# Per-block output-gate signalling, and x projections issued ahead of the bias in PSUM accumulation

A Trainium2 kernel in raw Bass, reviewed for correctness before it was run.

## The reference

~~~python
import numpy as np
import jax
import jax.numpy as jnp
def _softmax(x, axis=-1):
    return jax.nn.softmax(x, axis=axis)
def _gelu(x):
    return jax.nn.gelu(x, approximate=True)
def _silu(x):
    return jax.nn.silu(x)
def _sigmoid(x):
    return jax.nn.sigmoid(x)
def _layernorm(x, axis=-1, eps=1e-05):
    m = jnp.mean(x, axis=axis, keepdims=True)
    v = jnp.var(x, axis=axis, keepdims=True)
    return (x - m) / jnp.sqrt(v + eps)
def _scatter_add(tgt, idx, src, axis=0):
    return tgt.at[idx].add(src)
def _segment_sum(src, seg, n):
    return jax.ops.segment_sum(src, seg, n)
kernel_name = 'mk_cond_resid_d1_seqx_r4_a0b8fd'
def setup_inputs(seed: int=0):
    np.random.seed(seed)
    _w = jnp.asarray
    def _rec_inputs():
        import jax
        import jax.numpy as jnp
        _rk = jax.random.key(seed)
        x = -0.000125 + 0.9999 * jax.random.normal(jax.random.fold_in(_rk, 1), (32, 256, 256), jnp.float32)
        _lenS = 256 - jax.random.randint(jax.random.fold_in(_rk, 7), (32,), 0, max(1, 256 // 4) + 1, jnp.int32)
        _lenS2 = 256 - jax.random.randint(jax.random.fold_in(_rk, 8), (32,), 0, max(1, 256 // 4) + 1, jnp.int32)
        cond_1024 = -0.00493535 + 1.00056 * jax.random.normal(jax.random.fold_in(_rk, 11), (32, 256), jnp.float32)
        return (x, cond_1024)
    x, cond_1024 = _rec_inputs()
    def _L0_cond_setup():
        import jax, jax.numpy as jnp
        import numpy as np
        import math
        N, T, D, H = (64, 128, 256, 256)
        key = jax.random.key(seed)
        k1, k2, k3, k4 = jax.random.split(key, 4)
        x = jax.random.normal(k1, (N, T, D), dtype=jnp.float32)
        h0 = jax.random.normal(k2, (N, H), dtype=jnp.float32)
        Wx = jax.random.normal(k3, (D, 4 * H), dtype=jnp.float32) / math.sqrt(D)
        Wh = jax.random.normal(k4, (H, 4 * H), dtype=jnp.float32) / math.sqrt(H)
        b = jnp.zeros((4 * H,), dtype=jnp.float32)
        return {'x': x, 'h0': h0, 'Wx': Wx, 'Wh': Wh, 'b': b}
    _L0_cond_all = _L0_cond_setup()
    _L0_cond_in = {k: v for k, v in _L0_cond_all.items() if k in ('Wx', 'Wh', 'b')}
    del _L0_cond_all
    return {'x': x, 'cond_1024': cond_1024, 'L0_cond_Wx': _L0_cond_in['Wx'], 'L0_cond_Wh': _L0_cond_in['Wh'], 'L0_cond_b': _L0_cond_in['b']}
def reference(x, cond_1024, L0_cond_Wx, L0_cond_Wh, L0_cond_b):
    import jax
    import jax.numpy as jnp
    def _L0_cond_ref(x, h0, Wx, Wh, b):
        import jax, jax.numpy as jnp
        import numpy as np
        import math
        N, T, D, H = (64, 128, 256, 256)
        Hdim = h0.shape[1]
        xW = jnp.einsum('ntd,dg->ntg', x, Wx) + b
        def step(carry, xw_t):
            prev_h, prev_c = carry
            a = xw_t + prev_h @ Wh
            i = jax.nn.sigmoid(a[:, :Hdim])
            f = jax.nn.sigmoid(a[:, Hdim:2 * Hdim])
            o = jax.nn.sigmoid(a[:, 2 * Hdim:3 * Hdim])
            g = jnp.tanh(a[:, 3 * Hdim:])
            next_c = f * prev_c + i * g
            next_h = o * jnp.tanh(next_c)
            return ((next_h, next_c), next_h)
        c0 = jnp.zeros_like(h0)
        _, hs = jax.lax.scan(step, (h0, c0), jnp.swapaxes(xW, 0, 1))
        return jnp.swapaxes(hs, 0, 1)
    x = x + _L0_cond_ref(x, cond_1024, L0_cond_Wx, L0_cond_Wh, L0_cond_b)
    return x
_drawn_inputs = setup_inputs
def setup_inputs(seed=0):
    import zlib
    import numpy as np
    out = dict(_drawn_inputs(seed))
    spreads = {'L0_cond_b': (0.0, 0.1)}
    factors = {'cond_1024': 4.679}
    for name, (base, spread) in spreads.items():
        noise = np.random.default_rng([zlib.crc32(name.encode()), seed]).standard_normal(out[name].shape)
        drawn = base * np.exp(spread * noise) if base else spread * noise
        out[name] = jnp.asarray(drawn.astype(out[name].dtype))
    for name, factor in factors.items():
        out[name] = (out[name] * factor).astype(out[name].dtype)
    return out
~~~

## The kernel before

This version passed the check below.

~~~python
from contextlib import ExitStack
import concourse.bass as bass
from concourse import mybir
F32 = mybir.dt.float32
F16 = mybir.dt.float16
BF16 = mybir.dt.bfloat16
F32R = mybir.dt.float32r
I32 = mybir.dt.int32
ACT = mybir.ActivationFunctionType
ALU = mybir.AluOpType
AX_X = mybir.AxisListType.X
P = 128
B, T, D = 32, 256, 256
H = 256
GATES = 4
QUADS = P // B
HS = H // QUADS
BLOCKS = H // P
HB = BLOCKS * B
CHUNK = 8
SLOTS = 2
ROUND = CHUNK * SLOTS
ROUNDS = T // ROUND
ACT_STEPS = 4 * ROUND
DMA = 16 * QUADS
GATE_I, GATE_F, GATE_O, GATE_G = range(GATES)
INNER = (GATE_G, GATE_I, GATE_F)
HALF = CHUNK // 2
H_SCALE = 2.0 ** 14
W_TOP = 2.0 ** 14
W_LEAST = 2.0 ** -20
EXPONENT = 0x7F800000
PARTS = 3
def lstm_residual(nc, x, cond, Wx, Wh, bias, out):
    ctx = ExitStack()
    with ctx:
        def sb(name, shape, dt=F32):
            return ctx.enter_context(nc.sbuf_tensor(name, shape, dt))
        def sem(name):
            return ctx.enter_context(nc.semaphore(name))
        wx_raw = sb("wx_raw", [P, BLOCKS, GATES * H])
        wh_raw = sb("wh_raw", [P, BLOCKS, GATES * H])
        wx_hi = sb("wx_hi", [P, BLOCKS, BLOCKS, GATES, P], F32R)
        wx_lo = sb("wx_lo", [P, BLOCKS, BLOCKS, GATES, P], F32R)
        wh_hi = sb("wh_hi", [P, BLOCKS, BLOCKS, GATES, P], F16)
        wh_lo = sb("wh_lo", [P, BLOCKS, BLOCKS, GATES, P], F16)
        w_max = sb("w_max", [P, 1])
        w_all_max = sb("w_all_max", [P, 1])
        w_clamped = sb("w_clamped", [P, 1])
        w_pow2 = sb("w_pow2", [P, 1])
        w_inv = sb("w_inv", [P, 1])
        w_scale = sb("w_scale", [P, 1])
        full_scale = sb("full_scale", [P, 1])
        un_scale = sb("un_scale", [P, 1])
        bias_raw = sb("bias_raw", [B, B])
        bias_scaled = sb("bias_scaled", [B, B])
        bias_rest = sb("bias_rest", [B, B])
        bias_cut = sb("bias_cut", [B, PARTS, B], BF16)
        bias_parts = sb("bias_parts", [P, BLOCKS, GATES, P], BF16)
        ones = sb("ones", [P, CHUNK * B], BF16)
        cond_sb = sb("cond_sb", [P, HS])
        cond_T = sb("cond_T", [P, HB])
        cond_scaled = sb("cond_scaled", [P, HB])
        cond_rest = sb("cond_rest", [P, HB])
        cond_parts = sb("cond_parts", [P, PARTS, HB], BF16)
        x_sb = sb("x_sb", [P, SLOTS, CHUNK, HS])
        xT = sb("xT", [P, SLOTS, CHUNK, BLOCKS, B])
        xT_hi = sb("xT_hi", [P, BLOCKS, CHUNK, B], F32R)
        xT_lo = sb("xT_lo", [P, BLOCKS, CHUNK, B], F32R)
        yT = sb("yT", [P, SLOTS, CHUNK, HB])
        y_sb = sb("y_sb", [P, SLOTS, CHUNK, HS])
        h_hi = sb("h_hi", [P, HB], F16)
        h_lo = sb("h_lo", [P, HB], F16)
        h_f32 = sb("h_f32", [P, HB])
        gc = sb("gc", [P, BLOCKS, 2, B])
        sig_if = sb("sig_if", [P, BLOCKS, 2, B])
        prod = sb("prod", [P, BLOCKS, 2, B])
        sig_o = sb("sig_o", [P, HB])
        tanh_c = sb("tanh_c", [P, HB])
        gates = [ctx.enter_context(nc.psum_tensor(f"gates{s}", [P, BLOCKS, GATES, CHUNK, B], F32))
                 for s in range(SLOTS)]
        s_wx = sem("wx_loaded")
        s_wh = sem("wh_loaded")
        s_bias = sem("bias_loaded")
        s_cond = sem("cond_loaded")
        s_x = [sem(f"x_loaded{s}") for s in range(SLOTS)]
        s_stored = [sem(f"y_stored{s}") for s in range(SLOTS)]
        s_wmax = sem("w_max_ready")
        s_all_max = sem("w_all_max_ready")
        s_scale = sem("scale_steps")
        s_wxhi = sem("wx_hi_ready")
        s_wxlo = sem("wx_lo_ready")
        s_whi = sem("wh_hi_ready")
        s_wlo = sem("wh_lo_ready")
        s_const = sem("constants_ready")
        s_bstep = sem("bias_split_steps")
        s_bcut = sem("bias_cut")
        s_bparts = sem("bias_parts_in_rows")
        s_cstep = sem("cond_split_steps")
        s_cparts = sem("cond_parts_ready")
        s_czero = sem("c_zeroed")
        s_xT = sem("xT_ready")
        s_xhi = sem("xT_hi_ready")
        s_xlo = sem("xT_lo_ready")
        s_pg = [sem(f"g{m}_in_psum") for m in range(BLOCKS)]
        s_pif = [sem(f"if{m}_in_psum") for m in range(BLOCKS)]
        s_po = sem("o_in_psum")
        s_sig_if = [sem(f"sig_if{m}_ready") for m in range(BLOCKS)]
        s_sig_o = sem("sig_o_ready")
        s_tanh_g = sem("tanh_g_ready")
        s_tanh_c = [sem(f"tanh_c{m}_ready") for m in range(BLOCKS)]
        s_prod = [sem(f"prod{m}_ready") for m in range(BLOCKS)]
        s_c = [sem(f"c{m}_ready") for m in range(BLOCKS)]
        s_hi = [sem(f"h_hi{m}_ready") for m in range(BLOCKS)]
        s_h = [sem(f"h_f32_{m}_ready") for m in range(BLOCKS)]
        s_lo = [sem(f"h_lo{m}_ready") for m in range(BLOCKS)]
        s_yT = sem("yT_ready")
        s_y = sem("y_ready")
        block = ctx.enter_context(nc.Block())
        def quad(q):
            return slice(B * q, B * q + B)
        def hid(q):
            return slice(HS * q, HS * q + HS)
        def by_block(raw, m):
            return raw.rearrange("p (gq m r) -> p m gq r", m=BLOCKS, r=B)[:, m]
        def packed(tile):
            return tile.rearrange("p g (q r) -> p (g q) r", r=B)
        @block.sync
        def _(sp):
            def load_x(t0, slot):
                for q in range(QUADS):
                    sp.dma_start(x_sb[quad(q), slot], x[:, bass.ds(t0, CHUNK), hid(q)]).then_inc(s_x[slot], 16)
            def store_y(t0, slot):
                for q in range(QUADS):
                    sp.dma_start(out[:, bass.ds(t0, CHUNK), hid(q)], y_sb[quad(q), slot]).then_inc(s_stored[slot], 16)
            for q in range(0, QUADS, 2):
                sp.dma_start(wh_raw[quad(q)], Wh[hid(q), :].rearrange("(k r) n -> r k n", k=BLOCKS)).then_inc(s_wh, 16)
            load_x(0, 0)
            for q in range(QUADS):
                sp.dma_start(cond_sb[quad(q), :], cond[:, hid(q)]).then_inc(s_cond, 16)
            for q in range(0, QUADS, 2):
                sp.dma_start(wx_raw[quad(q)], Wx[hid(q), :].rearrange("(k r) n -> r k n", k=BLOCKS)).then_inc(s_wx, 16)
            load_x(CHUNK, 1)
            with sp.Fori(0, ROUNDS - 1) as turn:
                t0 = turn * ROUND
                for slot in range(SLOTS):
                    sp.wait_ge(s_xT, (turn * SLOTS + slot + 1) * BLOCKS)
                    load_x(t0 + ROUND + CHUNK * slot, slot)
                    sp.wait_ge(s_y, (turn * SLOTS + slot + 1) * 2)
                    store_y(t0 + CHUNK * slot, slot)
            for slot in range(SLOTS):
                sp.wait_ge(s_y, ((ROUNDS - 1) * SLOTS + slot + 1) * 2)
                store_y(T - ROUND + CHUNK * slot, slot)
            for slot in range(SLOTS):
                sp.wait_ge(s_stored[slot], DMA * ROUNDS)
        @block.gpsimd
        def _(pool):
            nc.gpsimd.memset(bias_parts[:].bitcast(I32), 0).then_inc(s_const, 1)
            nc.gpsimd.memset(ones[:, :], 1.0).then_inc(s_const, 1)
            pool.wait_ge(s_wmax, 1)
            nc.gpsimd.partition_all_reduce(w_all_max[:, :], w_max[:, :], P, bass.bass_isa.ReduceOp.max).then_inc(s_all_max, 1)
            pool.wait_ge(s_bias, 16 * BLOCKS)
            pool.wait_ge(s_scale, 6)
            nc.gpsimd.tensor_scalar(bias_scaled[:, :], bias_raw[:, :], full_scale[0:B, 0:1], None, ALU.mult).then_inc(s_bstep, 1)
            pool.wait_ge(s_bstep, 1)
            nc.gpsimd.tensor_copy(bias_cut[:, 0], bias_scaled[:, :]).then_inc(s_bstep, 1)
            pool.wait_ge(s_bstep, 2)
            nc.gpsimd.tensor_tensor(bias_rest[:, :], bias_scaled[:, :], bias_cut[:, 0], ALU.subtract).then_inc(s_bstep, 1)
            pool.wait_ge(s_bstep, 3)
            nc.gpsimd.tensor_copy(bias_cut[:, 1], bias_rest[:, :]).then_inc(s_bstep, 1)
            pool.wait_ge(s_bstep, 4)
            nc.gpsimd.tensor_tensor(bias_cut[:, 2], bias_rest[:, :], bias_cut[:, 1], ALU.subtract).then_inc(s_bcut, 1)
        @block.scalar
        def _(act):
            for q in range(1, QUADS, 2):
                act.dma_start(wh_raw[quad(q)], Wh[hid(q), :].rearrange("(k r) n -> r k n", k=BLOCKS)).then_inc(s_wh, 16)
            for m in range(BLOCKS):
                rows = GATES * QUADS
                act.dma_start(bias_raw[rows * m:rows * (m + 1), :],
                              bias.rearrange("(gq m r) -> m gq r", m=BLOCKS, r=B)[m]).then_inc(s_bias, 16)
            for q in range(1, QUADS, 2):
                act.dma_start(wx_raw[quad(q)], Wx[hid(q), :].rearrange("(k r) n -> r k n", k=BLOCKS)).then_inc(s_wx, 16)
            def cut_x(slot, chunk, k):
                act.wait_ge(s_xT, chunk * BLOCKS + k + 1)
                nc.scalar.activation(xT_hi[:, k], xT[:, slot, :, k, :], ACT.Copy).then_inc(s_xhi, 1)
            act.wait_ge(s_scale, 6)
            act.wait_ge(s_wx, DMA)
            for k in range(BLOCKS):
                for m in range(BLOCKS):
                    nc.scalar.activation(packed(wx_hi[:, k, m]), by_block(wx_raw[:, k], m), ACT.Copy,
                                         scale=full_scale[:, 0:1]).then_inc(s_wxhi, 1)
            for k in range(BLOCKS):
                for m in range(BLOCKS):
                    nc.scalar.activation(packed(wh_hi[:, k, m]), by_block(wh_raw[:, k], m), ACT.Copy,
                                         scale=w_scale[:, 0:1]).then_inc(s_whi, 1)
                cut_x(0, 0, k)
            act.wait_ge(s_const, 2)
            act.wait_ge(s_bcut, 1)
            for part in range(PARTS):
                act.dma_start(bias_parts[B * part:B * part + 1].rearrange("p m g n -> p (m g n)"),
                              bias_cut[:, part]).then_inc(s_bparts, 16)
            unscale = act.alloc_register("unscale")
            act.reg_load(unscale, un_scale[0:1, 0:1].bitcast(I32))
            def step(turn, s):
                t, slot, col = turn * ACT_STEPS + s, s % ROUND // CHUNK, s % CHUNK
                for m in range(BLOCKS):
                    act.wait_ge(s_pg[m], t + 1)
                    nc.scalar.activation(gc[:, m, 0, :], gates[slot][:, m, GATE_G, col, :], ACT.Tanh,
                                         scale=unscale).then_inc(s_tanh_g, 1)
                    act.wait_ge(s_pif[m], t + 1)
                    nc.scalar.activation(sig_if[:, m], gates[slot][:, m, GATE_I:GATE_F + 1, col, :], ACT.Sigmoid,
                                         scale=unscale).then_inc(s_sig_if[m], 1)
                act.wait_ge(s_po, t + 1)
                nc.scalar.activation(sig_o[:, :].rearrange("p (m b) -> p m b", b=B), gates[slot][:, :, GATE_O, col, :],
                                     ACT.Sigmoid, scale=unscale).then_inc(s_sig_o, 1)
                for m in range(BLOCKS):
                    act.wait_ge(s_c[m], t + 1)
                    nc.scalar.activation(tanh_c[:, quad(m)], gc[:, m, 1, :], ACT.Tanh).then_inc(s_tanh_c[m], 1)
            def steps(turn, count, last=False):
                for s in range(count):
                    step(turn, s)
                    if s % CHUNK < BLOCKS and not (last and s >= count - CHUNK):
                        cut_x(1 - s % ROUND // CHUNK, turn * (ACT_STEPS // CHUNK) + s // CHUNK + 1, s % CHUNK)
            with act.Fori(0, T // ACT_STEPS - 1) as turn:
                steps(turn, ACT_STEPS)
            steps(T // ACT_STEPS - 1, ACT_STEPS, last=True)
        @block.tensor
        def _(pe):
            def add_bias(slot, g, m):
                nc.tensor.matmul(gates[slot][:, m, g], bias_parts[:, m, g], ones[:, :].rearrange("p (s b) -> p s b", b=B),
                                 start=(g in (GATE_I, GATE_O)), stop=False, skip_group_check=True)
            def project(slot, g, m, k, weights, inputs):
                nc.tensor.matmul(gates[slot][:, m, g], weights[:, k, m, g], inputs[:, k],
                                 start=False, stop=False, skip_group_check=True)
            CHUNK_WORK = [("bias", g, m, 0) for g in range(GATES) for m in range(BLOCKS)]
            CHUNK_WORK += [(kind, g, m, k) for k in range(BLOCKS) for kind in ("hi", "cross")
                           for g in range(GATES) for m in range(BLOCKS)]
            CHUNK_WORK += [("lo", g, m, k) for k in range(BLOCKS) for g in range(GATES) for m in range(BLOCKS)]
            STEP_WORK = -(-len(CHUNK_WORK) // CHUNK)
            FILL = 1
            def chunk_work(slot, chunk, col, first, end):
                for at in range(STEP_WORK * col + first, min(STEP_WORK * col + end, len(CHUNK_WORK))):
                    kind, g, m, k = CHUNK_WORK[at]
                    begins = g == 0 and m == 0
                    if kind == "bias":
                        add_bias(slot, g, m)
                    elif kind == "hi":
                        if begins:
                            pe.wait_ge(s_xhi, chunk * BLOCKS + k + 1)
                        project(slot, g, m, k, wx_hi, xT_hi)
                    elif kind == "cross":
                        project(slot, g, m, k, wx_lo, xT_hi)
                    else:
                        if begins:
                            pe.wait_ge(s_xlo, chunk * BLOCKS + k + 1)
                        project(slot, g, m, k, wx_hi, xT_lo)
            def accumulate(slot, col, g, m, k, weights, state):
                return nc.tensor.matmul(gates[slot][:, m, g, col], weights[:, k, m, g], state[:, quad(k)],
                                        start=False, stop=False, skip_group_check=True)
            def leading(slot, col, k, m, which):
                for g in which:
                    accumulate(slot, col, g, m, k, wh_hi, h_hi)
                    accumulate(slot, col, g, m, k, wh_lo, h_hi)
            def finish(slot, col, m):
                accumulate(slot, col, GATE_G, m, 1, wh_hi, h_lo).then_inc(s_pg[m], 1)
                accumulate(slot, col, GATE_I, m, 1, wh_hi, h_lo)
                accumulate(slot, col, GATE_F, m, 1, wh_hi, h_lo).then_inc(s_pif[m], 1)
            def step(turn, s, last=False):
                t, slot, col = turn * ROUND + s, s // CHUNK, s % CHUNK
                pe.wait_ge(s_hi[0], t)
                leading(slot, col, 0, 0, INNER)
                leading(slot, col, 0, 1, INNER)
                pe.wait_ge(s_hi[1], t)
                leading(slot, col, 1, 0, INNER)
                pe.wait_ge(s_lo[0], t)
                for m in range(BLOCKS):
                    for g in INNER:
                        accumulate(slot, col, g, m, 0, wh_hi, h_lo)
                pe.wait_ge(s_lo[1], t)
                finish(slot, col, 0)
                leading(slot, col, 1, 1, INNER)
                finish(slot, col, 1)
                ahead = not (last and slot == SLOTS - 1)
                for m in range(BLOCKS):
                    if ahead and m < FILL:
                        chunk_work(1 - slot, turn * SLOTS + slot + 1, col, m, m + 1)
                    pe.wait_ge(s_tanh_g, t * BLOCKS + m + 1)
                    for k in range(BLOCKS):
                        leading(slot, col, k, m, (GATE_O,))
                        done = accumulate(slot, col, GATE_O, m, k, wh_hi, h_lo)
                done.then_inc(s_po, 1)
                if ahead:
                    chunk_work(1 - slot, turn * SLOTS + slot + 1, col, FILL, STEP_WORK)
            pe.wait_ge(s_wxhi, BLOCKS * BLOCKS)
            pe.wait_ge(s_wxlo, BLOCKS * BLOCKS)
            pe.wait_ge(s_bparts, 16 * PARTS)
            chunk_work(0, 0, 0, 0, len(CHUNK_WORK))
            pe.wait_ge(s_cparts, PARTS)
            pe.wait_ge(s_whi, BLOCKS * BLOCKS)
            pe.wait_ge(s_wlo, BLOCKS * BLOCKS)
            for m, g, done in [(m, g, d) for m in range(BLOCKS)
                               for g, d in ((GATE_G, s_pg[m]), (GATE_I, None), (GATE_F, s_pif[m]))] \
                    + [(0, GATE_O, None), (1, GATE_O, s_po)]:
                if g == GATE_O:
                    pe.wait_ge(s_tanh_g, m + 1)
                for k in range(BLOCKS):
                    for part in range(PARTS):
                        accumulate(0, 0, g, m, k, wh_hi, cond_parts[:, part])
                        end = accumulate(0, 0, g, m, k, wh_lo, cond_parts[:, part])
                if done is not None:
                    end.then_inc(done, 1)
            chunk_work(1, 1, 0, 0, STEP_WORK)
            for s in range(1, ROUND):
                step(0, s)
            with pe.Fori(1, ROUNDS - 1) as turn:
                for s in range(ROUND):
                    step(turn, s)
            for s in range(ROUND):
                step(ROUNDS - 1, s, last=True)
        @block.vector
        def _(dve):
            def transpose_x(slot, loads, k):
                if k == 0:
                    dve.wait_ge(s_x[slot], DMA * loads)
                nc.vector.transpose(xT[:, slot, :, k, :], x_sb[:, slot, :, quad(k)]).then_inc(s_xT, 1)
            def rest_x(slot, chunk, k):
                dve.wait_ge(s_xhi, chunk * BLOCKS + k + 1)
                nc.vector.tensor_tensor(xT_lo[:, k], xT[:, slot, :, k, :], xT_hi[:, k].bitcast(F32),
                                        ALU.subtract).then_inc(s_xlo, 1)
            def residual(t, s):
                slot, col = s // CHUNK, s % CHUNK
                dve.wait_ge(s_h[1], t + 1)
                nc.vector.scalar_tensor_tensor(yT[:, slot, col], h_f32[:, :], 1.0 / H_SCALE,
                                               xT[:, slot, col].rearrange("p k b -> p (k b)"),
                                               ALU.mult, ALU.add).then_inc(s_yT, 1)
            def transpose_y(slot, half):
                steps = slice(HALF * half, HALF * half + HALF)
                nc.vector.transpose(y_sb[:, slot, steps].rearrange("p t c -> p (t c)"),
                                    yT[:, slot, steps].rearrange("p t c -> p (t c)")).then_inc(s_y, 1)
            def wait_stored(turn, slot):
                if isinstance(turn, int) and turn == 0:
                    return
                dve.wait_ge(s_stored[slot], turn * DMA)
            def background(turn, s, first, last):
                t, slot, col = turn * ROUND + s, s // CHUNK, s % CHUNK
                chunk = turn * SLOTS + slot
                if not (last and slot == SLOTS - 1):
                    if col < BLOCKS:
                        if col == 0 and not (first and s == 0):
                            dve.wait_ge(s_yT, t)
                        transpose_x(1 - slot, turn + 1 + slot, col)
                    elif col < 2 * BLOCKS:
                        rest_x(1 - slot, chunk + 1, col - BLOCKS)
                if 4 <= col < 6 and not (first and slot == 0):
                    if col == 4:
                        wait_stored(turn - 1 if slot == 0 else turn, 1 - slot)
                    transpose_y(1 - slot, col - 4)
            def step(turn, s, first=False, last=False):
                t = turn * ROUND + s
                if not (first and s == 0):
                    residual(t - 1, (s - 1) % ROUND)
                background(turn, s, first, last)
                for m in range(BLOCKS):
                    dve.wait_ge(s_sig_if[m], t + 1)
                    nc.vector.tensor_tensor(prod[:, m], sig_if[:, m], gc[:, m], ALU.mult).then_inc(s_prod[m], 1)
                    dve.wait_ge(s_prod[m], t + 1)
                    nc.vector.tensor_tensor(gc[:, m, 1], prod[:, m, 0], prod[:, m, 1], ALU.add).then_inc(s_c[m], 1)
                def h_part(dst, m, done):
                    nc.vector.scalar_tensor_tensor(dst[:, quad(m)], sig_o[:, quad(m)], H_SCALE, tanh_c[:, quad(m)],
                                                   ALU.mult, ALU.mult).then_inc(done[m], 1)
                def h_rest(m):
                    dve.wait_ge(s_h[m], t + 1)
                    nc.vector.tensor_tensor(h_lo[:, quad(m)], h_f32[:, quad(m)], h_hi[:, quad(m)],
                                            ALU.subtract).then_inc(s_lo[m], 1)
                dve.wait_ge(s_tanh_c[0], t + 1)
                h_part(h_hi, 0, s_hi)
                h_part(h_f32, 0, s_h)
                dve.wait_ge(s_tanh_c[1], t + 1)
                h_part(h_hi, 1, s_hi)
                h_rest(0)
                h_part(h_f32, 1, s_h)
                h_rest(1)
            nc.vector.memset(gc[:, :, :, :], 0.0).then_inc(s_czero, 1)
            dve.wait_ge(s_wh, DMA)
            nc.vector.tensor_reduce(w_max[:, :], wh_raw[:, :, :].rearrange("p k n -> p (k n)"), AX_X, ALU.max,
                                    apply_absolute_value=True).then_inc(s_wmax, 1)
            transpose_x(0, 1, 0)
            transpose_x(0, 1, 1)
            dve.wait_ge(s_cond, DMA)
            nc.vector.transpose(cond_T[:, :], cond_sb[:, :]).then_inc(s_cstep, 1)
            dve.wait_ge(s_cstep, 1)
            nc.vector.tensor_scalar(cond_scaled[:, :], cond_T[:, :], H_SCALE, None, ALU.mult).then_inc(s_cstep, 1)
            dve.wait_ge(s_cstep, 2)
            nc.vector.tensor_copy(cond_parts[:, 0], cond_scaled[:, :]).then_inc(s_cparts, 1)
            dve.wait_ge(s_cparts, 1)
            nc.vector.tensor_tensor(cond_rest[:, :], cond_scaled[:, :], cond_parts[:, 0], ALU.subtract).then_inc(s_cstep, 1)
            dve.wait_ge(s_cstep, 3)
            nc.vector.tensor_copy(cond_parts[:, 1], cond_rest[:, :]).then_inc(s_cparts, 1)
            dve.wait_ge(s_cparts, 2)
            nc.vector.tensor_tensor(cond_parts[:, 2], cond_rest[:, :], cond_parts[:, 1], ALU.subtract).then_inc(s_cparts, 1)
            dve.wait_ge(s_all_max, 1)
            nc.vector.tensor_scalar(w_clamped[:, :], w_all_max[:, :], W_LEAST, None, ALU.max).then_inc(s_scale, 1)
            dve.wait_ge(s_scale, 1)
            nc.vector.tensor_scalar(w_pow2[:, :].bitcast(I32), w_clamped[:, :].bitcast(I32), EXPONENT, None,
                                    ALU.bitwise_and).then_inc(s_scale, 1)
            dve.wait_ge(s_scale, 2)
            nc.vector.reciprocal(w_inv[:, :], w_pow2[:, :]).then_inc(s_scale, 1)
            nc.vector.tensor_scalar(un_scale[:, :], w_pow2[:, :], 1.0 / (W_TOP * H_SCALE), None, ALU.mult).then_inc(s_scale, 1)
            dve.wait_ge(s_scale, 4)
            nc.vector.tensor_scalar(full_scale[:, :], w_inv[:, :], W_TOP * H_SCALE, None, ALU.mult).then_inc(s_scale, 1)
            nc.vector.tensor_scalar(w_scale[:, :], w_inv[:, :], W_TOP, None, ALU.mult).then_inc(s_scale, 1)
            dve.wait_ge(s_scale, 6)
            for k in range(BLOCKS):
                for m in range(BLOCKS):
                    dve.wait_ge(s_wxhi, k * BLOCKS + m + 1)
                    nc.vector.scalar_tensor_tensor(packed(wx_lo[:, k, m]), by_block(wx_raw[:, k], m), full_scale[:, 0:1],
                                                   packed(wx_hi[:, k, m]).bitcast(F32), ALU.mult, ALU.subtract).then_inc(s_wxlo, 1)
            for k in range(BLOCKS):
                for m in range(BLOCKS):
                    dve.wait_ge(s_whi, k * BLOCKS + m + 1)
                    nc.vector.scalar_tensor_tensor(packed(wh_lo[:, k, m]), by_block(wh_raw[:, k], m), w_scale[:, 0:1],
                                                   packed(wh_hi[:, k, m]), ALU.mult, ALU.subtract).then_inc(s_wlo, 1)
                rest_x(0, 0, k)
            dve.wait_ge(s_czero, 1)
            for s in range(ROUND):
                step(0, s, first=True)
            with dve.Fori(1, ROUNDS - 1) as turn:
                for s in range(ROUND):
                    step(turn, s)
            for s in range(ROUND):
                step(ROUNDS - 1, s, last=True)
            residual(T - 1, ROUND - 1)
            wait_stored(ROUNDS - 1, SLOTS - 1)
            dve.wait_ge(s_yT, T)
            for half in range(2):
                transpose_y(SLOTS - 1, half)
_INS = ["x", "cond_1024", "L0_cond_Wx", "L0_cond_Wh", "L0_cond_b"]
def kernel(**inputs):
    import numpy as _np
    import concourse.bacc as _bacc
    from concourse import mybir as _mybir
    from concourse.bass_utils import run_bass_kernel_spmd as _run
    nc = _bacc.Bacc("TRN2", target_bir_lowering=False, num_devices=1)
    arrays, args = {}, []
    for name in _INS:
        a = _np.ascontiguousarray(inputs[name])
        arrays[f"in_{name}"] = a
        args.append(nc.dram_tensor(f"in_{name}", a.shape, _mybir.dt.from_np(a.dtype), kind="ExternalInput").ap())
    shape = arrays["in_x"].shape
    args.append(nc.dram_tensor("out_y", shape, _mybir.dt.from_np(arrays["in_x"].dtype), kind="ExternalOutput").ap())
    lstm_residual(nc, *args)
    r = _run(nc, [arrays], core_ids=[0])
    return r.results[0]["out_y"]
~~~

## The change

The change shortens the serial path of each LSTM step. The output gate gets one semaphore per hidden block, so ScalarE can run sigmoid(o) and tanh(c) of block 0 while TensorE still accumulates the output gate of block 1. The x projections of the next chunk now open each PSUM bank, and the bias matmuls follow one region per step, filling the time in which TensorE waits for tanh(g). VectorE makes both fp32 copies of h before it computes the low-order remainders.

~~~diff
--- before.py
+++ after.py
@@ -103,9 +103,9 @@
         s_xhi = sem("xT_hi_ready")
         s_xlo = sem("xT_lo_ready")
         s_pg = [sem(f"g{m}_in_psum") for m in range(BLOCKS)]
         s_pif = [sem(f"if{m}_in_psum") for m in range(BLOCKS)]
-        s_po = sem("o_in_psum")
+        s_po = [sem(f"o{m}_in_psum") for m in range(BLOCKS)]
         s_sig_if = [sem(f"sig_if{m}_ready") for m in range(BLOCKS)]
         s_sig_o = sem("sig_o_ready")
         s_tanh_g = sem("tanh_g_ready")
         s_tanh_c = [sem(f"tanh_c{m}_ready") for m in range(BLOCKS)]
@@ -209,12 +209,12 @@
                                          scale=unscale).then_inc(s_tanh_g, 1)
                     act.wait_ge(s_pif[m], t + 1)
                     nc.scalar.activation(sig_if[:, m], gates[slot][:, m, GATE_I:GATE_F + 1, col, :], ACT.Sigmoid,
                                          scale=unscale).then_inc(s_sig_if[m], 1)
-                act.wait_ge(s_po, t + 1)
-                nc.scalar.activation(sig_o[:, :].rearrange("p (m b) -> p m b", b=B), gates[slot][:, :, GATE_O, col, :],
-                                     ACT.Sigmoid, scale=unscale).then_inc(s_sig_o, 1)
-                for m in range(BLOCKS):
+                for m in range(BLOCKS):
+                    act.wait_ge(s_po[m], t + 1)
+                    nc.scalar.activation(sig_o[:, quad(m)], gates[slot][:, m, GATE_O, col, :], ACT.Sigmoid,
+                                         scale=unscale).then_inc(s_sig_o, 1)
                     act.wait_ge(s_c[m], t + 1)
                     nc.scalar.activation(tanh_c[:, quad(m)], gc[:, m, 1, :], ACT.Tanh).then_inc(s_tanh_c[m], 1)
             def steps(turn, count, last=False):
                 for s in range(count):
@@ -225,36 +225,26 @@
                 steps(turn, ACT_STEPS)
             steps(T // ACT_STEPS - 1, ACT_STEPS, last=True)
         @block.tensor
         def _(pe):
-            def add_bias(slot, g, m):
-                nc.tensor.matmul(gates[slot][:, m, g], bias_parts[:, m, g], ones[:, :].rearrange("p (s b) -> p s b", b=B),
-                                 start=(g in (GATE_I, GATE_O)), stop=False, skip_group_check=True)
-            def project(slot, g, m, k, weights, inputs):
-                nc.tensor.matmul(gates[slot][:, m, g], weights[:, k, m, g], inputs[:, k],
-                                 start=False, stop=False, skip_group_check=True)
-            CHUNK_WORK = [("bias", g, m, 0) for g in range(GATES) for m in range(BLOCKS)]
-            CHUNK_WORK += [(kind, g, m, k) for k in range(BLOCKS) for kind in ("hi", "cross")
-                           for g in range(GATES) for m in range(BLOCKS)]
-            CHUNK_WORK += [("lo", g, m, k) for k in range(BLOCKS) for g in range(GATES) for m in range(BLOCKS)]
-            STEP_WORK = -(-len(CHUNK_WORK) // CHUNK)
-            FILL = 1
-            def chunk_work(slot, chunk, col, first, end):
-                for at in range(STEP_WORK * col + first, min(STEP_WORK * col + end, len(CHUNK_WORK))):
-                    kind, g, m, k = CHUNK_WORK[at]
-                    begins = g == 0 and m == 0
-                    if kind == "bias":
-                        add_bias(slot, g, m)
-                    elif kind == "hi":
-                        if begins:
-                            pe.wait_ge(s_xhi, chunk * BLOCKS + k + 1)
-                        project(slot, g, m, k, wx_hi, xT_hi)
-                    elif kind == "cross":
-                        project(slot, g, m, k, wx_lo, xT_hi)
-                    else:
-                        if begins:
-                            pe.wait_ge(s_xlo, chunk * BLOCKS + k + 1)
-                        project(slot, g, m, k, wx_hi, xT_lo)
+            PRODUCTS = [(kind, g, m, k) for k in range(BLOCKS) for kind in ("hi", "cross")
+                        for g in range(GATES) for m in range(BLOCKS)]
+            PRODUCTS += [("lo", g, m, k) for k in range(BLOCKS) for g in range(GATES) for m in range(BLOCKS)]
+            REGIONS = [(g, m) for g in range(GATES) for m in range(BLOCKS)]
+            STEP_WORK = len(PRODUCTS) // CHUNK
+            def chunk_bias(slot, col):
+                for g, m in REGIONS[max(col - 1, 0):(col if col < CHUNK - 1 else None)]:
+                    nc.tensor.matmul(gates[slot][:, m, g], bias_parts[:, m, g],
+                                     ones[:, :].rearrange("p (s b) -> p s b", b=B),
+                                     start=False, stop=False, skip_group_check=True)
+            def chunk_work(slot, chunk, col):
+                for kind, g, m, k in PRODUCTS[STEP_WORK * col:STEP_WORK * (col + 1)]:
+                    weights, inputs = {"hi": (wx_hi, xT_hi), "cross": (wx_lo, xT_hi), "lo": (wx_hi, xT_lo)}[kind]
+                    if g == 0 and m == 0 and kind != "cross":
+                        pe.wait_ge(s_xhi if kind == "hi" else s_xlo, chunk * BLOCKS + k + 1)
+                    nc.tensor.matmul(gates[slot][:, m, g], weights[:, k, m, g], inputs[:, k],
+                                     start=(kind == "hi" and k == 0 and g in (GATE_I, GATE_O)), stop=False,
+                                     skip_group_check=True)
             def accumulate(slot, col, g, m, k, weights, state):
                 return nc.tensor.matmul(gates[slot][:, m, g, col], weights[:, k, m, g], state[:, quad(k)],
                                         start=False, stop=False, skip_group_check=True)
             def leading(slot, col, k, m, which):
@@ -280,37 +270,40 @@
                 finish(slot, col, 0)
                 leading(slot, col, 1, 1, INNER)
                 finish(slot, col, 1)
                 ahead = not (last and slot == SLOTS - 1)
-                for m in range(BLOCKS):
-                    if ahead and m < FILL:
-                        chunk_work(1 - slot, turn * SLOTS + slot + 1, col, m, m + 1)
+                if ahead:
+                    chunk_bias(1 - slot, col)
+                for m in range(BLOCKS):
                     pe.wait_ge(s_tanh_g, t * BLOCKS + m + 1)
                     for k in range(BLOCKS):
                         leading(slot, col, k, m, (GATE_O,))
                         done = accumulate(slot, col, GATE_O, m, k, wh_hi, h_lo)
-                done.then_inc(s_po, 1)
+                    done.then_inc(s_po[m], 1)
                 if ahead:
-                    chunk_work(1 - slot, turn * SLOTS + slot + 1, col, FILL, STEP_WORK)
+                    chunk_work(1 - slot, turn * SLOTS + slot + 1, col)
             pe.wait_ge(s_wxhi, BLOCKS * BLOCKS)
             pe.wait_ge(s_wxlo, BLOCKS * BLOCKS)
+            for col in range(CHUNK):
+                chunk_work(0, 0, col)
             pe.wait_ge(s_bparts, 16 * PARTS)
-            chunk_work(0, 0, 0, 0, len(CHUNK_WORK))
+            for col in range(CHUNK):
+                chunk_bias(0, col)
             pe.wait_ge(s_cparts, PARTS)
             pe.wait_ge(s_whi, BLOCKS * BLOCKS)
             pe.wait_ge(s_wlo, BLOCKS * BLOCKS)
             for m, g, done in [(m, g, d) for m in range(BLOCKS)
                                for g, d in ((GATE_G, s_pg[m]), (GATE_I, None), (GATE_F, s_pif[m]))] \
-                    + [(0, GATE_O, None), (1, GATE_O, s_po)]:
+                    + [(m, GATE_O, s_po[m]) for m in range(BLOCKS)]:
                 if g == GATE_O:
                     pe.wait_ge(s_tanh_g, m + 1)
                 for k in range(BLOCKS):
                     for part in range(PARTS):
                         accumulate(0, 0, g, m, k, wh_hi, cond_parts[:, part])
                         end = accumulate(0, 0, g, m, k, wh_lo, cond_parts[:, part])
                 if done is not None:
                     end.then_inc(done, 1)
-            chunk_work(1, 1, 0, 0, STEP_WORK)
+            chunk_work(1, 1, 0)
             for s in range(1, ROUND):
                 step(0, s)
             with pe.Fori(1, ROUNDS - 1) as turn:
                 for s in range(ROUND):
@@ -376,10 +369,10 @@
                 h_part(h_hi, 0, s_hi)
                 h_part(h_f32, 0, s_h)
                 dve.wait_ge(s_tanh_c[1], t + 1)
                 h_part(h_hi, 1, s_hi)
+                h_part(h_f32, 1, s_h)
                 h_rest(0)
-                h_part(h_f32, 1, s_h)
                 h_rest(1)
             nc.vector.memset(gc[:, :, :, :], 0.0).then_inc(s_czero, 1)
             dve.wait_ge(s_wh, DMA)
             nc.vector.tensor_reduce(w_max[:, :], wh_raw[:, :, :].rearrange("p k n -> p (k n)"), AX_X, ALU.max,
~~~

## The check

The check is the build for the chip, then a run in the instruction-level simulator with its race detector on. The run must end, and the outputs must be finite and agree with the reference within bounds. The ways it can end:

A. it passes
B. a data race: two accesses to the same memory (SBUF, PSUM or DRAM) that nothing orders, a PSUM bank conflict among them
C. a semaphore race: a wait that different increments can meet, or an increment or clear that is not ordered with a wait and can change what the wait sees
D. deadlock or hang: instructions wait on each other for ever, whether the build finds the cycle, the simulator stops, or the run times out
E. NaN or inf turns up in an output or on the way
F. wrong values: finite, but they differ from the reference by more than the check allows
G. a read of memory that was never written or still holds another tile's data, or an access out of bounds
H. the build refuses the kernel: no space, an operand or instruction that the hardware rules do not allow, or a check of the builder such as low-precision accumulation
I. the chip stops the program with an error

## The review, before the run

**PSUM groups (safe).** Each gates tensor is 8 KiB per partition, which is four banks: (m, I/F) and (m, O/G) for each m. `PRODUCTS` has 48 entries and `STEP_WORK` is 6, so nothing is dropped.
- `start` is set only for `hi`, k = 0, g in (I, O). That is the first matmul in each bank, and F and G follow onto cleared bits.
- `chunk_bias` takes no region at col 0, regions 0 to 5 at cols 1 to 6, and regions 6 and 7 at col 7. Each comes after its region's first product.

**x buffers and progress (safe).** PE now needs `s_xhi` of the next chunk at the end of col 0. ACT issues that `cut_x` after its own col-0 step, which needs only O matmuls already issued, so PE stalls but there is no cycle. `xT_hi` is last read at col 5 and `xT_lo` at col 7. Both are rewritten only after later PE steps.

**Semaphore counts (safe).** `s_po[m]` rises once per step, in the t = 0 prologue too, and ACT waits for `t + 1`. `s_tanh_g` still rises by two per step.

**DVE reorder (safe).** `h_rest(m)` still waits on `s_h[m]`. `residual` waits on `s_h[1]`, which now precedes both remainders.

**sig_o (safe).** `tanh_c[m]` follows `sig_o[m]` on ACT, so DVE's wait on `s_tanh_c[m]` still covers it.

**h_hi (least trusted).** There is one `h_hi` buffer. In step t ≥ 1, PE reads both halves for the output gate of each m:
- m = 0 runs first, then `done.then_inc(s_po[m], 1)` fires `s_po[0]`.
- m = 1 then runs `leading(slot, col, k, m, (GATE_O,))`, which at k = 0 reads `h_hi[:, quad(0)]` again.

DVE overwrites that half with `h_part(h_hi, 0, s_hi)`, behind only `dve.wait_ge(s_tanh_c[0], t + 1)`. Tracing that wait back:
- ACT's `tanh_c[0]` follows `sig_o[0]`, which waits on `s_po[0]`.
- It also waits on `s_c[0]`, and earlier on `s_pg` and `s_pif` of both blocks.
- Every one of these PE increments precedes the O matmuls of m = 1.

So the block-1 reads and the block-0 write have no ordering. Before the change, a single `s_po` after both blocks gated `tanh_c[0]` and covered them. At t = 0 the prologue reads `cond_parts`, so the first exposed step is t = 1. `h_lo` is safe: both `h_rest` calls follow `s_tanh_c[1]`, hence `s_po[1]`.

**Bank (m = 1, O/G), a second hole.** ACT's order is now sig_o[0], tanh_c[0], sig_o[1], tanh_c[1]. DVE can raise `s_hi[0]` after tanh_c[0] while sig_o[1] is still reading `gates[slot][:, 1, GATE_O, col]`.
- PE's next step waits only on `s_hi[0]`, then `leading(slot, col, 0, 1, INNER)` writes G of m = 1 at col + 1. That is the same 2 KiB bank on all partitions.
- The Trainium skill's PSUM page says two engines on one bank and quadrant collide even at different addresses.
- From col 0 to col 1 the `s_xhi` wait happens to order the two, because that `cut_x` follows sig_o[1]. From col 1 to col 2 `chunk_work` contains no wait, so nothing does.
- The old code read both O blocks before tanh_c[0].

**Values.** Block-1 O is a few short matmuls, against two ACT instructions and a DVE one, so the numbers would probably come out right. A detector that follows semaphore ordering still sees both pairs as unordered.

**Build.** One more semaphore and operand shapes like those already used give no reason for refusal.

Chances: A 4%, B 92%, C 1%, D 1%, E 0%, F 1%, G 0%, H 1%, I 0%.

Forecast: B

## The result

The version failed with a data race.

~~~text
RaceCondition: Single-core race (core 0)
WRITE(h_hi) without proper synchronization with prior op READ(h_hi) which is PE instruction #203, but this WRITE is only synchronized with PE instructions through #201.
Prior Instruction I-2768 :  PE Matmult out=[dt.float32@gates0_set+1568:[[2048, 128], [1, 32]]] in=[dt.float16@h_hi_set:[[64, 128], [1, 32]], dt.float16@wh_lo_set+768:[[2048, 128], [1, 128]]] start_tensor_calc=False stop_tensor_calc=False tile_size=(128, 128) tile_position=(0, 0) 
Current Instruction I-5786 : DVE TensorScalarPtr wait:S[tanh_c0_ready]>=2 out=[dt.float16@h_hi_set:[[64, 128], [1, 32]]] in=[dt.float32@sig_o_set:[[64, 128], [1, 32]], 16384, dt.float32@tanh_c_set:[[64, 128], [1, 32]]] op0=AluOpType.mult reverse0=False op1=AluOpType.mult reverse1=False apply_transpose=False is_tensor_scalar_addr=False is_scalar_tensor_tensor=True is_tensor_tensor_scan=False negate_second_output=False  update:S[h_hi0_ready]++1
~~~

## The repair

A later version passed the same check. Against the failing version:

~~~diff
--- before.py
+++ after.py
@@ -69,8 +69,8 @@
         xT_lo = sb("xT_lo", [P, BLOCKS, CHUNK, B], F32R)
         yT = sb("yT", [P, SLOTS, CHUNK, HB])
         y_sb = sb("y_sb", [P, SLOTS, CHUNK, HS])
-        h_hi = sb("h_hi", [P, HB], F16)
-        h_lo = sb("h_lo", [P, HB], F16)
+        h_hi = sb("h_hi", [P, 2, HB], F16)
+        h_lo = sb("h_lo", [P, 2, HB], F16)
         h_f32 = sb("h_f32", [P, HB])
         gc = sb("gc", [P, BLOCKS, 2, B])
         sig_if = sb("sig_if", [P, BLOCKS, 2, B])
@@ -249,23 +249,26 @@
                                         start=False, stop=False, skip_group_check=True)
             def leading(slot, col, k, m, which):
                 for g in which:
-                    accumulate(slot, col, g, m, k, wh_hi, h_hi)
-                    accumulate(slot, col, g, m, k, wh_lo, h_hi)
+                    accumulate(slot, col, g, m, k, wh_hi, h_hi[:, 1 - col % 2])
+                    accumulate(slot, col, g, m, k, wh_lo, h_hi[:, 1 - col % 2])
+            def rest(slot, col, k, m, g):
+                return accumulate(slot, col, g, m, k, wh_hi, h_lo[:, 1 - col % 2])
             def finish(slot, col, m):
-                accumulate(slot, col, GATE_G, m, 1, wh_hi, h_lo).then_inc(s_pg[m], 1)
-                accumulate(slot, col, GATE_I, m, 1, wh_hi, h_lo)
-                accumulate(slot, col, GATE_F, m, 1, wh_hi, h_lo).then_inc(s_pif[m], 1)
+                rest(slot, col, 1, m, GATE_G).then_inc(s_pg[m], 1)
+                rest(slot, col, 1, m, GATE_I)
+                rest(slot, col, 1, m, GATE_F).then_inc(s_pif[m], 1)
             def step(turn, s, last=False):
                 t, slot, col = turn * ROUND + s, s // CHUNK, s % CHUNK
                 pe.wait_ge(s_hi[0], t)
                 leading(slot, col, 0, 0, INNER)
+                pe.wait_ge(s_sig_o, t * BLOCKS)
                 leading(slot, col, 0, 1, INNER)
                 pe.wait_ge(s_hi[1], t)
                 leading(slot, col, 1, 0, INNER)
                 pe.wait_ge(s_lo[0], t)
                 for m in range(BLOCKS):
                     for g in INNER:
-                        accumulate(slot, col, g, m, 0, wh_hi, h_lo)
+                        rest(slot, col, 0, m, g)
                 pe.wait_ge(s_lo[1], t)
                 finish(slot, col, 0)
                 leading(slot, col, 1, 1, INNER)
@@ -277,7 +280,7 @@
                     pe.wait_ge(s_tanh_g, t * BLOCKS + m + 1)
                     for k in range(BLOCKS):
                         leading(slot, col, k, m, (GATE_O,))
-                        done = accumulate(slot, col, GATE_O, m, k, wh_hi, h_lo)
+                        done = rest(slot, col, k, m, GATE_O)
                     done.then_inc(s_po[m], 1)
                 if ahead:
                     chunk_work(1 - slot, turn * SLOTS + slot + 1, col)
@@ -358,18 +361,19 @@
                     nc.vector.tensor_tensor(prod[:, m], sig_if[:, m], gc[:, m], ALU.mult).then_inc(s_prod[m], 1)
                     dve.wait_ge(s_prod[m], t + 1)
                     nc.vector.tensor_tensor(gc[:, m, 1], prod[:, m, 0], prod[:, m, 1], ALU.add).then_inc(s_c[m], 1)
+                hi, lo = h_hi[:, s % 2], h_lo[:, s % 2]
                 def h_part(dst, m, done):
                     nc.vector.scalar_tensor_tensor(dst[:, quad(m)], sig_o[:, quad(m)], H_SCALE, tanh_c[:, quad(m)],
                                                    ALU.mult, ALU.mult).then_inc(done[m], 1)
                 def h_rest(m):
                     dve.wait_ge(s_h[m], t + 1)
-                    nc.vector.tensor_tensor(h_lo[:, quad(m)], h_f32[:, quad(m)], h_hi[:, quad(m)],
+                    nc.vector.tensor_tensor(lo[:, quad(m)], h_f32[:, quad(m)], hi[:, quad(m)],
                                             ALU.subtract).then_inc(s_lo[m], 1)
                 dve.wait_ge(s_tanh_c[0], t + 1)
-                h_part(h_hi, 0, s_hi)
+                h_part(hi, 0, s_hi)
                 h_part(h_f32, 0, s_h)
                 dve.wait_ge(s_tanh_c[1], t + 1)
-                h_part(h_hi, 1, s_hi)
+                h_part(hi, 1, s_hi)
                 h_part(h_f32, 1, s_h)
                 h_rest(0)
                 h_rest(1)
~~~

## Which parts matter

Each of these was run through the same check:

- only the part of the repair at lines 72 to 73 (from `h_hi = sb("h_hi", [P, HB], F16)`) of the failing version: was refused by the build ("IndexError: slice (Some(0), Some(32), None) for dimension 1 is out of range [0, 2] for [128, 2, 64] /   line 307, in _: step(0, s) /   line 261, in step: leading(slot, col, 0, 0, INNER)")
- only the part of the repair at lines 252 to 257 (from `accumulate(slot, col, g, m, k, wh_hi, h_hi)`) of the failing version: was refused by the build ("IndexError: too many indices for AP: access pattern is 1-dimensional, but 2 were indexed /   line 309, in _: step(0, s) /   line 263, in step: leading(slot, col, 0, 0, INNER)")
- only the part of the repair at lines 361 to 372 (from `def h_part(dst, m, done):`) of the failing version: was refused by the build ("IndexError: too many indices for AP: access pattern is 1-dimensional, but 2 were indexed /   line 313, in lstm_residual: @block.vector /   line 420, in _: step(0, s, first=True)")
- the repair without its part at lines 72 to 73 (from `h_hi = sb("h_hi", [P, HB], F16)`) of the failing version: was refused by the build ("IndexError: too many indices for AP: access pattern is 1-dimensional, but 2 were indexed /   line 310, in _: step(0, s) /   line 263, in step: leading(slot, col, 0, 0, INNER)")
- the repair without its part at lines 262 to 262 (from `leading(slot, col, 0, 1, INNER)`) of the failing version: failed with a data race ("PsumBankConflict: PSUM bank conflict (core 0): PE WRITE(gates0) and the earlier Activation READ(gates0) both use PSUM bank 3, partitions 0-31, and nothing orders them: the earlier instruction is Activation instruction #35 and engine PE is only synchronized with Activation instructions through #34. Two engines may not access one 2048-byte PSUM bank within the same 32-partition quadrant at the same time, reads included and whether or not their bytes overlap (here partitions 0-127 on Activation and 0-127 on PE): the bank is one single-ported RAM per partiti")
- the repair without its part at lines 268 to 268 (from `accumulate(slot, col, g, m, 0, wh_hi, h_lo)`) of the failing version: was refused by the build ("IndexError: slice (Some(0), Some(32), None) for dimension 1 is out of range [0, 2] for [128, 2, 64] /   line 227, in lstm_residual: @block.tensor /   line 310, in _: step(0, s)")

## Why

**Cause.** `h_hi` is one buffer. In each step from t = 1 on, PE reads both of its halves for the output gate of block 0, then reads both again for block 1. The change puts `done.then_inc(s_po[m], 1)` inside the loop over blocks, so `s_po[0]` fires before the block-1 reads.

ACT now waits on `s_po[0]` alone for `sig_o[0]`, and next issues `tanh_c[0]`. DVE writes half 0 with `h_part(h_hi, 0, s_hi)` behind `dve.wait_ge(s_tanh_c[0], t + 1)`. The latest PE increment in that chain is `s_po[0]`. In the old code one `s_po` fired after both blocks and gated the one sigmoid over both, so `tanh_c[0]` came after every read.

**Decoding the message.**
- The DVE instruction waits for `tanh_c0_ready` >= 2, so t = 1.
- The PE output `gates0_set+1568` is 1024 + 2·256 + 32: block 1, `GATE_O`, column 1.
- The weights `wh_lo_set+768` are 512 + 2·128: k = 0, block 1, `GATE_O`.
- The input is `h_hi` at offset 0, the half DVE writes.

Counting matmuls from 1 gives the tool's numbers.
- The prologue issues 48 products, 8 bias, 96 on `cond_parts` and 6 ahead, which makes 158.
- Step 1 issues 36 for the inner gates, 1 bias and 6 for block-0 O, ending at 201.

So #201 carries `s_po[0]`. Numbers #202 and #203 are the `wh_hi` and `wh_lo` matmuls of `leading` for k = 0, m = 1. DVE is ordered through #201 and overwrites what #203 reads.

**Repair, first part.** `h_hi` becomes two buffers. PE reads `1 - col % 2` and DVE writes `s % 2`. `CHUNK` and `ROUND` are even, so step t reads what step t−1 wrote. The buffer written in step t was last read by PE in step t−1. Those reads precede the step-t PE increments that `tanh_c[0]` depends on. The old reader is therefore finished: this is a cure, not silence.

**Repair, second part.** `pe.wait_ge(s_sig_o, t * BLOCKS)` closes a different hole. Without it the otherwise repaired kernel fails with a PSUM bank conflict on bank 3 of `gates0`, which holds block 1 O and G. ACT reads it in `sig_o[1]` while PE, ordered only through `tanh_c[0]`, may start `leading(slot, col, 0, 1, INNER)`. `s_sig_o` rises twice per step, so t·2 covers both sigmoids of step t−1.

In that message, Activation #35 is a `sig_o[1]` after a `tanh_c[0]` under two counts. It belongs to step 1 if the nine `act.dma_start` calls are numbered and to step 2 if not. Step 1 into step 2 is the first pair nothing orders.

**What the runs decide.** The run without the wait shows that the wait is needed and that the buffering does not replace it. The other partial versions were refused by the build because their shapes no longer matched, so they say nothing about either race. The wait alone was not run. By the code it sits in PE's next step and cannot order DVE's write of `h_hi`.

Doubling `h_lo` seems unnecessary for the race, because both `h_rest` calls follow `s_tanh_c[1]` and hence `s_po[1]`. A version with only `h_hi` doubled was not run. The `rest` helper only carries the new indexing. The reordered products and bias, and the earlier `h_part(h_f32, 1, s_h)`, stay in the passing version and are not part of the fault.

**Not settled.** No run shows whether the failing version's output values were wrong.

## On a chip

The missing `h_hi` ordering is in the code itself, so on a chip DVE could overwrite the half before PE reads it and block 1's output gate would use the wrong h; the intervening ACT and DVE instructions make that timing unlikely, and no chip run is shown. The bank conflict behind it is the greater danger, since the Trainium skill's page "PSUM — Partial Sum Buffer" says the hardware does not arbitrate such accesses but raises `PSUM_COLLISION`, with colliding reads mostly wrong.

## The review in hindsight

The forecast was right, and so was the place. The deciding step was to trace `dve.wait_ge(s_tanh_c[0], t + 1)` back to its PE increments and find that "Every one of these PE increments precedes the O matmuls of m = 1." It also set t = 1 as the first exposed step, because the prologue reads `cond_parts`; the tool's wait value of 2 confirms that.

The second hole it named, `sig_o[1]` against PE's next G write in the same bank, is the conflict that appears when the repair's wait is left out. The review relied on ordering rather than on how long the instructions take, and declined to clear the race because the numbers would probably come out right. That remark about the values is neither confirmed nor refuted by any run. No step in it is contradicted by the evidence.

## What to carry to other kernels

When one completion signal is split into several, some of them earlier, list everything the old signal ordered, including the release of input buffers for rewriting and of PSUM banks, not only the result it announced. For each shared buffer, trace the next writer's wait back to the exact instruction that increments it and check that no reader of the old contents comes after that instruction. Treat PSUM by bank and quadrant: a consumer still reading one block's gate conflicts with a matmul into another column or gate of the same bank. Here a second buffer removed the reuse hazard on `h_hi` but not the bank conflict, as the run without the added wait shows; a doubled buffer still needs the check that its earlier reader has finished.
